# A change to a kernel

A Trainium2 kernel in Tile for eight cores. Each change is traced through the code before it is run; then its result is given, and at the end why.

## The inputs

From the reference program:

~~~python
kernel_name = 'mk_metaformer_d1_conv_nhwc256_r2_977fab'
~~~

The reference program's inputs, by name, type and shape, before any split over the cores:

~~~text
x: bfloat16 [4, 32, 32, 128]
L0_conv_w_offset: bfloat16 [3, 3, 128, 27]
L0_conv_b_offset: bfloat16 [27]
L0_conv_filt: bfloat16 [128, 128, 3, 3]
L0_ffn_gate_w: bfloat16 [128, 8]
L0_ffn_gate_b: bfloat16 [8]
L0_ffn_W1: bfloat16 [8, 128, 256]
L0_ffn_b1: bfloat16 [8, 256]
L0_ffn_W2: bfloat16 [8, 256, 128]
L0_ffn_b2: bfloat16 [8, 128]
~~~

## The kernel

This version passes the check below.

~~~python
import numpy as np
import concourse.bass as bass
from concourse import mybir
F32 = mybir.dt.float32
BF16 = mybir.dt.bfloat16
F16 = mybir.dt.float16
ALU = mybir.AluOpType
ACT = mybir.ActivationFunctionType
CORES = 8
TILES = 4
CHUNKS = 6
E = 8
def input_shard_spec():
    return {"x": (("core_a", "core_b"), None, None, None)}
def kernel(tc, ins, outs):
    nc = tc.nc
    out = outs[0]
    x = ins["x"].rearrange("b h w c -> (b h w) c")
    p = np.arange(128)
    a, w = p // 32, p % 32
    base = np.zeros((128, 27), np.float32)
    base[:, 0:9] = (a + 2)[:, None]
    base[:, 9:18] = w[:, None] + (np.arange(9) % 3)[None, :] - 1
    tie = np.tile(-1e-6 * np.arange(8, dtype=np.float32), (128, 1))
    const_np = np.concatenate(
        [
            np.eye(128, dtype=np.float32),
            base,
            np.tile(np.arange(32, dtype=np.float32), (128, 1)),
            tie,
            a[:, None],
            a[:, None] + 4,
            np.ones((128, 1)),
        ],
        axis=1,
    ).astype(np.float32)
    const_dram = nc.inline_tensor(np.ascontiguousarray(const_np), name="const_tab")
    flags_np = np.full((2, CHUNKS + 1), 1e-6, np.float32)
    flags_np[1, CHUNKS] = 16
    flags_np[0, CHUNKS] = 0
    flags_np[0, 0] = 3e38
    flags_np[1, CHUNKS - 1] = 3e38
    flags_dram = nc.inline_tensor(flags_np, name="flag_tab")
    zeros_dram = nc.inline_tensor(np.zeros((1, 1024), np.float32), name="zero_tab")
    with (
        tc.sbuf_pool(name="cst", bufs=1) as cst,
        tc.sbuf_pool(name="wk", bufs=2) as wk,
        tc.sbuf_pool(name="big", bufs=1) as big,
        tc.psum_pool(name="pA", bufs=1) as pA,
        tc.psum_pool(name="pB", bufs=4) as pB,
        tc.psum_pool(name="pO", bufs=1) as pO,
        tc.psum_pool(name="pC", bufs=2) as pC,
    ):
        nc.scalar.preload_act_table(ACT.Gelu)
        pid = nc.sync.partition_id()
        half = pid % 2
        xl = big.tile([128, CHUNKS, 128], BF16, name="xl")
        flags = cst.tile([128, CHUNKS + 1], F32, name="flags")
        cf = cst.tile([128, 198], F32, name="cf")
        woff = cst.tile([128, 9, 27], BF16, name="woff")
        boff = cst.tile([128, 27], BF16, name="boff")
        filt = cst.tile([128, 1152], BF16, name="filt")
        gw = cst.tile([128, 8], BF16, name="gw")
        gbb = cst.tile([128, 8], BF16, name="gbb")
        gwb = cst.tile([128, 8], BF16, name="gwb")
        w1b = cst.tile([128, 8, 256], BF16, name="w1b")
        b2p = cst.tile([128, 128], BF16, name="b2p")
        w1 = cst.tile([128, 8, 256], BF16, name="w1")
        w2 = cst.tile([128, 8, 2, 128], BF16, name="w2")
        warm = cst.tile([128, 512], BF16, name="warm")
        nc.vector.memset(warm[:], 0.5)
        for i in range(16):
            pw = pB.tile([128, 512], F32, name="pw", tag="B")
            nc.tensor.matmul(pw[:], lhsT=warm[:, 0:128], rhs=warm[:], start=True, stop=True)
        nc.scalar.dma_start(out=cf[:], in_=const_dram[:, :])
        nc.sync.dma_start(
            out=xl[:, 1:5, :], in_=x[bass.ds(half * 512, 512), :].rearrange("(j p) c -> p j c", p=128)
        )
        nc.sync.dma_start(
            out=xl[:, 0:6:5, :],
            in_=x[bass.ds(half * 384, 640), :].rearrange("(g p) c -> p g c", p=128)[:, 0:5:4, :],
        )
        nc.sync.dma_start(out=flags[:], in_=flags_dram[bass.ds(half, 1), :].broadcast_to([128, CHUNKS + 1]))
        nc.scalar.dma_start(out=woff[:], in_=ins["L0_conv_w_offset"].rearrange("i j c o -> c (i j) o"))
        nc.scalar.dma_start(
            out=boff[:], in_=ins["L0_conv_b_offset"].rearrange("(a o) -> a o", a=1).broadcast_to([128, 27])
        )
        nc.sync.dma_start(out=filt[:], in_=ins["L0_conv_filt"].rearrange("f c i j -> f (c i j)"))
        nc.sync.dma_start(out=w1[1:128], in_=ins["L0_ffn_W1"][:, 1:128, :].rearrange("e d h -> d e h"))
        nc.sync.dma_start(
            out=w1b[1:128],
            in_=ins["L0_ffn_W1"][:, 0:1, :].rearrange("e a h -> a e h").broadcast_to([127, 8, 256]),
        )
        nc.sync.dma_start(out=w1[0:1], in_=ins["L0_ffn_b1"].rearrange("(a e) h -> a e h", a=1))
        nc.sync.dma_start(
            out=w1b[0:1].rearrange("a e h -> a (e h)"), in_=zeros_dram[:, :].bitcast(BF16)
        )
        nc.sync.dma_start(out=gw[:], in_=ins["L0_ffn_gate_w"][:, :])
        nc.sync.dma_start(out=gwb[:], in_=ins["L0_ffn_gate_w"][0:1, :].broadcast_to([128, 8]))
        nc.sync.dma_start(
            out=gbb[:], in_=ins["L0_ffn_gate_b"].rearrange("(a o) -> a o", a=1).broadcast_to([128, 8])
        )
        nc.gpsimd.memset(b2p[:], 0.0)
        nc.sync.dma_start(out=b2p[0:8, :], in_=ins["L0_ffn_b2"][:, :])
        nc.sync.dma_start(out=w2[:], in_=ins["L0_ffn_W2"].rearrange("e (k h) d -> h e k d", k=2))
        ident = cst.tile([128, 128], F16, name="ident")
        identb = cst.tile([128, 128], BF16, name="identb")
        basec = cst.tile([128, 27], F32, name="basec")
        mhalf = cst.tile([128, 8], F32, name="mhalf")
        iota = cf[:, 155:187]
        lo_y, hi_y, ones = cf[:, 195:196], cf[:, 196:197], cf[:, 197:198]
        xT = [big.tile([128, CHUNKS, 4, 32], F16, name=f"xT{i}") for i in range(3)]
        xTr = [v[:].rearrange("c j r w -> c (j r) w") for v in xT]
        Z = [[big.tile([128, 3, 128], F16, name=f"Z{ki}_{j}") for j in range(5)] for ki in range(3)]
        filtT = cst.tile([128, 9, 128], F16, name="filtT")
        offA = big.tile([128, TILES, 27], F32, name="offA")
        off = [offA[:, t] for t in range(TILES)]
        mkA = big.tile([128, TILES, 9], F32, name="mkA")
        okA = big.tile([128, TILES, 9], F32, name="okA")
        tres = [big.tile([128, 2, 128], F32, name=f"tres{q}") for q in range(2)]
        res = big.tile([128, TILES, 128], F32, name="res")
        xn2T = [big.tile([128, 2, 128], F16, name=f"xn2T{q}") for q in range(2)]
        xn2s = [big.tile([128, 128], F16, name=f"xn2_{t}") for t in range(TILES)]
        cwp = [big.tile([128, 2, 128], F16, name=f"cwp{q}") for q in range(2)]
        cws = [big.tile([128, 2, 8], F32, name=f"cw{q}") for q in range(2)]
        w1c = cst.tile([128, 8, 256], F16, name="w1c")
        gwc = cst.tile([128, 8], F16, name="gwc")
        gbt = cst.tile([128, 8], F32, name="gbt")
        nc.gpsimd.memset(mhalf[:], -0.5)
        nc.gpsimd.memset(xTr[0][:, :, 0:1], 0.0)
        nc.gpsimd.memset(xTr[2][:, :, 31:32], 0.0)
        nc.gpsimd.tensor_copy(identb[:], cf[:, 0:128])
        GROUPS = [slice(1, 3), slice(3, 5), slice(0, 6, 5)]
        mv = [big.tile([128, 2, 2], F32, name=f"mv{g}") for g in range(3)]
        rs = [big.tile([128, 2], F32, name=f"rs{g}") for g in range(3)]
        nm = [big.tile([128, 2], F32, name=f"nm{g}") for g in range(3)]
        xn = [big.tile([128, 2, 128], F16, name=f"xn{g}") for g in range(3)]
        pxs, sts = [None] * 3, [None] * 3
        def ln_stats(g):
            xg = xl[:, GROUPS[g], :]
            st = wk.tile([128, 2, 6], F32, name="st")
            for i in range(2):
                nc.vector.bn_stats(st[:, i, :], xg[:, i, :])
            sts[g] = st
        def ln_rstd(g):
            for i in range(2):
                nc.vector.bn_aggr(mv[g][:, i, :], sts[g][:, i, :])
            if g < 2:
                nc.vector.tensor_scalar_add(rs[g][:], mv[g][:, :, 1], 1e-6)
            else:
                nc.vector.tensor_tensor(rs[g][:], mv[g][:, :, 1], flags[:, 0:6:5], ALU.add)
            nc.gpsimd.tensor_tensor(rs[g][:], rs[g][:], mhalf[:, 0:2], ALU.pow)
        def ln_norm(g, eng):
            xg = xl[:, GROUPS[g], :]
            nc.vector.scalar_tensor_tensor(nm[g][:], mv[g][:, :, 0], -1.0, rs[g][:], ALU.mult, ALU.mult)
            px = pB.tile([128, 2, 4, 32], F16, name="px", tag="B")
            for i in range(2):
                sc, bi = rs[g][:, i : i + 1], nm[g][:, i : i + 1]
                if eng is nc.scalar and i == 1:
                    nc.scalar.activation(xn[g][:, i, :], xg[:, i, :], ACT.Identity, bias=bi, scale=sc)
                else:
                    nc.vector.tensor_scalar(xn[g][:, i, :], xg[:, i, :], sc, bi, ALU.mult, ALU.add)
            for i in range(2):
                nc.tensor.transpose(px[:, i].rearrange("c r w -> c (r w)"), xn[g][:, i, :], ident[:])
            pxs[g] = px
        def ln_copy(g, copy):
            px, sl = pxs[g], GROUPS[g]
            copy(xT[0][:, sl, :, 1:32], px[:, :, :, 0:31])
            copy(xT[1][:, sl], px[:])
            copy(xT[2][:, sl, :, 0:31], px[:, :, :, 1:32])
        def filt_transposes():
            fv = filt[:].rearrange("f (c k) -> f k c", k=9)
            for g in range(3):
                pt = pB.tile([128, 3, 128], BF16, name="pt", tag="B")
                for k in range(3):
                    nc.tensor.transpose(pt[:, k, :], fv[:, 3 * g + k, :], identb[:])
                nc.scalar.copy(filtT[:, 3 * g : 3 * g + 3, :], pt[:])
        def make_off(t):
            po = pO.tile([128, 27], F32, name="po", tag="O")
            for k in range(9):
                ki, kj = divmod(k, 3)
                r = 4 * t + 3 + ki
                nc.tensor.matmul(
                    po[:],
                    lhsT=xTr[kj][:, r : r + 4, :].rearrange("c r w -> c (r w)"),
                    rhs=woff[:, k, :],
                    start=(k == 0),
                    stop=(k == 8),
                )
            nc.vector.tensor_add(off[t], po[:], basec[:])
            nc.scalar.activation(mkA[:, t], off[t][:, 18:27], ACT.Tanh, scale=0.5)
        def near_mask(t):
            nc.vector.tensor_scalar(okA[:, t], off[t][:, 0:9], lo_y, None, ALU.is_ge)
            nc.vector.scalar_tensor_tensor(okA[:, t], off[t][:, 0:9], hi_y, okA[:, t], ALU.is_le, ALU.mult)
        def make_z(j, ki):
            pz = pB.tile([128, 3, 128], F32, name="pz", tag="B")
            r = 4 * j + 1 + ki
            nc.tensor.matmul(
                pz[:],
                lhsT=xTr[1][:, r : r + 4, :].rearrange("c r w -> c (r w)"),
                rhs=filtT[:, 3 * ki : 3 * ki + 3, :],
                start=True,
                stop=True,
            )
            nc.scalar.copy(Z[ki][j][:], pz[:])
        SEQ = [1, 0, 2, 3]
        SLOT = {t: i % 2 for i, t in enumerate(SEQ)}
        dds = [big.tile([128, 9, 40], F32, name=f"dd{i}") for i in range(2)]
        mks = [big.tile([128, 9], F32, name=f"mk{i}") for i in range(2)]
        hhs = [big.tile([128, 9, 40], F16, name=f"hh{i}") for i in range(2)]
        hys = [big.tile([128, 9, 8, 2], F16, name=f"hy{i}") for i in range(2)]
        def hat_dist(t, eng, ks=slice(0, 9)):
            dd, n = dds[SLOT[t]][:, ks], ks.stop - ks.start
            eng.tensor_tensor(
                dd[:, :, 0:32],
                off[t][:, 9:18][:, ks].unsqueeze(2).to_broadcast([128, n, 32]),
                iota.unsqueeze(1).to_broadcast([128, n, 32]),
                ALU.subtract,
            )
            eng.tensor_tensor(
                dd[:, :, 32:40],
                off[t][:, 0:9][:, ks].unsqueeze(2).to_broadcast([128, n, 8]),
                iota[:, 0:8].unsqueeze(1).to_broadcast([128, n, 8]),
                ALU.subtract,
            )
            nc.scalar.activation(dd, dd, ACT.Abs)
        def hat_mask(t):
            nc.gpsimd.tensor_scalar(mkA[:, t], mkA[:, t], 0.5, 0.5, ALU.mult, ALU.add)
            nc.gpsimd.tensor_tensor(mks[SLOT[t]][:], mkA[:, t], okA[:, t], ALU.mult)
        def hat_weights(t, ks=slice(0, 9)):
            hh, hy, n = hhs[SLOT[t]][:, ks], hys[SLOT[t]][:, ks], ks.stop - ks.start
            nc.vector.tensor_scalar(hh, dds[SLOT[t]][:, ks], 1.0, -1.0, ALU.min, ALU.add)
            nc.vector.tensor_tensor(
                hy,
                hh[:, :, 32:40].unsqueeze(3).to_broadcast([128, n, 8, 2]),
                mks[SLOT[t]][:, ks].unsqueeze(2).unsqueeze(3).to_broadcast([128, n, 8, 2]),
                ALU.mult,
            )
        STEPS = [(t, ki) for t in SEQ for ki in range(3)]
        STs, pss, Ss, pcs = {}, {}, {}, {}
        def products(t, ki):
            hh, hy = hhs[SLOT[t]], hys[SLOT[t]]
            ST = wk.tile([128, 3, 8, 16, 2], F16, name="ST", bufs=4)
            for kj in (2, 0, 1):
                k = 3 * ki + kj
                eng = nc.gpsimd if kj == 2 and ki < 2 and (t, ki) != STEPS[0] else nc.vector
                eng.tensor_tensor(
                    ST[:, kj],
                    hy[:, k].unsqueeze(2).to_broadcast([128, 8, 16, 2]),
                    hh[:, k, 0:32].rearrange("p (a b) -> p a b", b=2).unsqueeze(1).to_broadcast([128, 8, 16, 2]),
                    ALU.mult,
                )
            STs[t, ki] = ST
        def transposes(t, ki):
            ps = pB.tile([128, 3, 2, 128], F16, name="ps", tag="B")
            for kj in range(3):
                for ch in range(2):
                    nc.tensor.transpose(
                        ps[:, kj, ch, :],
                        STs[t, ki][:, kj, 4 * ch : 4 * ch + 4].rearrange("p a b c -> p (a b c)"),
                        ident[:],
                    )
            s = wk.tile([128, 3, 2, 128], F16, name="S", bufs=4)
            if ki < 2:
                nc.scalar.copy(s[:], ps[:])
            else:
                nc.vector.tensor_copy(s[:], ps[:])
            Ss[t, ki] = s
        def gather(t, ki):
            if ki == 0:
                pcs[t] = pO.tile([128, 128], F32, name="pc", tag="O")
            for kj in range(3):
                for ch in range(2):
                    nc.tensor.matmul(
                        pcs[t][:],
                        lhsT=Ss[t, ki][:, kj, ch, :],
                        rhs=Z[ki][t + ch][:, kj, :],
                        start=(ki == 0 and kj == 0 and ch == 0),
                        stop=(ki == 2 and kj == 2 and ch == 1),
                    )
        ln2 = {}
        def residual(t):
            q, i = divmod(t, 2)
            nc.vector.tensor_add(tres[q][:, i, :], pcs[t][:], res[:, t, :])
        def ln2_stats(t):
            q, i = divmod(t, 2)
            tr = tres[q][:, i, :]
            st2 = wk.tile([128, 6], F32, name="st2")
            mv2 = wk.tile([128, 2], F32, name="mv2")
            nc.vector.bn_stats(st2[:], tr)
            nc.vector.bn_aggr(mv2[:], st2[:])
            rs2 = wk.tile([128, 1], F32, name="rs2")
            nc.vector.tensor_scalar_add(rs2[:], mv2[:, 1:2], 1e-5)
            nc.gpsimd.tensor_tensor(rs2[:], rs2[:], mhalf[:, 0:1], ALU.pow)
            ln2[t] = (mv2, rs2)
        def ln2_norm(t):
            q, i = divmod(t, 2)
            mv2, rs2 = ln2[t]
            nm2 = wk.tile([128, 1], F32, name="nm2")
            nc.vector.scalar_tensor_tensor(nm2[:], mv2[:, 0:1], -1.0, rs2[:], ALU.mult, ALU.mult)
            nc.vector.tensor_scalar(
                xn2s[t][:, 1:128], tres[q][:, i, 1:128], rs2[:], nm2[:], ALU.mult, ALU.add
            )
        def ln2_transpose(t):
            q, i = divmod(t, 2)
            pt2 = pA.tile([128, 128], F16, name="pt2", tag="A")
            nc.tensor.transpose(pt2[:], xn2s[t][:], ident[:])
            nc.scalar.copy(xn2T[q][:, i, :], pt2[:])
        lgs = [big.tile([128, 2, 8], F32, name=f"lg{q}") for q in range(2)]
        m8s = [big.tile([128, 2, 8], F32, name=f"m8{q}") for q in range(2)]
        ths = [big.tile([128, 2, 8], F32, name=f"th{q}") for q in range(2)]
        def gate_a(q):
            pg = pA.tile([128, 2, 8], F32, name="pg", tag="A")
            for i in range(2):
                nc.tensor.matmul(pg[:, i, :], lhsT=xn2T[q][:, i, :], rhs=gwc[:], start=True, stop=True)
            lg, m8, th = lgs[q], m8s[q], ths[q]
            nc.vector.tensor_tensor(lg[:], pg[:], gbt[:].unsqueeze(1).to_broadcast([128, 2, 8]), ALU.add)
            for i in range(2):
                nc.vector.max(m8[:, i, :], lg[:, i, :])
            z = wk.tile([128, 2, 8], F32, name="z")
            nc.vector.tensor_tensor(z[:], lg[:], m8[:, :, 0:1].to_broadcast([128, 2, 8]), ALU.subtract)
            nc.scalar.activation(th[:], z[:], ACT.Tanh, scale=0.5)
        def gate_b(q):
            lg, m8, th = lgs[q], m8s[q], ths[q]
            den = wk.tile([128, 2, 8], F32, name="den")
            nc.vector.tensor_scalar(den[:], th[:], -1.0, 1.0, ALU.mult, ALU.add)
            nc.vector.reciprocal(den[:], den[:])
            ex = wk.tile([128, 2, 8], F32, name="ex")
            nc.vector.scalar_tensor_tensor(ex[:], th[:], 1.0, den[:], ALU.add, ALU.mult)
            sm = wk.tile([128, 2], F32, name="sm")
            nc.vector.reduce_sum(sm[:], ex[:], axis=mybir.AxisListType.X)
            nc.vector.reciprocal(sm[:], sm[:])
            sel = wk.tile([128, 2, 8], F32, name="sel")
            for i in range(2):
                nc.vector.tensor_scalar(
                    sel[:, i, :], lg[:, i, :], m8[:, i, 1:2], sm[:, i : i + 1], ALU.is_ge, ALU.mult
                )
            nc.vector.tensor_mul(cws[q][:], sel[:], ex[:])
            nc.gpsimd.tensor_copy(cwp[q][:, :, 0:8], cws[q][:])
        paccs, cwTs = {}, {}
        def expert_bias(q):
            pct = pA.tile([128, 2, 128], F16, name="pct", tag="A")
            for i in range(2):
                nc.tensor.transpose(pct[:, i, :], cwp[q][:, i, :], ident[:])
            cwTs[q] = wk.tile([128, 2, 128], F16, name="cwT")
            nc.vector.tensor_copy(cwTs[q][:], pct[:])
        hs, mines = {}, {}
        def ffn_up(t, g):
            ph = pB.tile([128, 2, 2, 128], F32, name="ph", tag="B")
            for j in range(2):
                for kc in range(2):
                    nc.tensor.matmul(
                        ph[:, j, kc, :],
                        lhsT=w1c[:, 2 * g + j, 128 * kc : 128 * kc + 128],
                        rhs=xn2T[t // 2][:, t % 2, :],
                        start=True,
                        stop=True,
                    )
            h = wk.tile([128, 2, 2, 128], BF16, name="h", bufs=6)
            nc.scalar.activation(h[:], ph[:], ACT.Gelu)
            hs[t, g] = h
        def ffn_down(t, gs):
            q, i = divmod(t, 2)
            n = 2 * len(gs)
            py = pB.tile([128, n, 128], F32, name="py", tag="B")
            for j in range(n):
                h = hs[t, gs[j // 2]]
                for kc in range(2):
                    nc.tensor.matmul(
                        py[:, j, :],
                        lhsT=h[:, j % 2, kc, :],
                        rhs=w2[:, 2 * gs[0] + j, kc, :],
                        start=(kc == 0),
                        stop=(kc == 1),
                    )
            return py
        def ffn_sum(t, gs, last):
            q, i = divmod(t, 2)
            n = 2 * len(gs)
            py = ffn_down(t, gs)
            ys = wk.tile([128, n, 128], F16, name="ys")
            nc.vector.tensor_tensor(
                ys[:], py[:], cws[q][:, i, 2 * gs[0] : 2 * gs[0] + n].unsqueeze(2).to_broadcast([128, n, 128]), ALU.mult
            )
            for j in range(n):
                nc.tensor.matmul(
                    paccs[t][:], lhsT=ident[:], rhs=ys[:, j, :], start=False, stop=(last and j == n - 1)
                )
        def ffn(t):
            q, i = divmod(t, 2)
            mine = big.tile([128, 128], BF16, name=f"mine{t}")
            mines[t] = mine
            ffn_up(t, 0)
            ffn_up(t, 1)
            if t == SEQ[0]:
                expert_bias(0)
            if t == SEQ[2]:
                expert_bias(1)
            paccs[t] = pC.tile([128, 128], F32, name="pacc", tag="C")
            nc.tensor.matmul(paccs[t][:], lhsT=cwTs[q][:, i, :], rhs=b2p[:], start=True, stop=False)
            ffn_sum(t, [0, 1], False)
            ffn_up(t, 2)
            ffn_up(t, 3)
            if t != SEQ[-1]:
                ffn_sum(t, [2, 3], True)
                nc.vector.tensor_add(mine[:], paccs[t][:], tres[q][:, i, :])
            else:
                ffn_sum(t, [2], True)
                acc = wk.tile([128, 128], F32, name="acc")
                nc.vector.tensor_add(acc[:], paccs[t][:], tres[q][:, i, :])
                py = ffn_down(t, [3])
                for j in range(2):
                    nc.vector.scalar_tensor_tensor(
                        (mine if j else acc)[:], py[:, j, :], cws[q][:, i, 6 + j : 7 + j], acc[:], ALU.mult, ALU.add
                    )
        ov = out.rearrange("b h w c -> (b h w) c").rearrange("(r t p) c -> p t r c", r=8, t=TILES, p=128)
        def far_samples():
            bad = big.tile([128, TILES, 9], F32, name="bad")
            nc.vector.tensor_mul(bad[:], mkA[:], okA[:])
            nc.vector.tensor_sub(bad[:], mkA[:], bad[:])
            ya = big.tile([128, TILES, 9], F32, name="ya")
            for t in range(TILES):
                for ki in range(3):
                    nc.vector.tensor_scalar(
                        ya[:, t, 3 * ki : 3 * ki + 3],
                        off[t][:, 3 * ki : 3 * ki + 3],
                        flags[:, CHUNKS : CHUNKS + 1],
                        float(ki - 3 + 4 * t),
                        ALU.add,
                        ALU.add,
                    )
            hxa = big.tile([128, TILES, 9, 32], F16, name="hxa")
            for t in range(TILES):
                dx = wk.tile([128, 9, 32], F32, name="dx")
                nc.vector.tensor_tensor(
                    dx[:],
                    off[t][:, 9:18].unsqueeze(2).to_broadcast([128, 9, 32]),
                    iota.unsqueeze(1).to_broadcast([128, 9, 32]),
                    ALU.subtract,
                )
                nc.scalar.activation(dx[:], dx[:], ACT.Abs)
                nc.vector.tensor_scalar(hxa[:, t], dx[:], 1.0, -1.0, ALU.min, ALU.add)
            with tc.For_i(0, 8) as c:
                xc = wk.tile([128, 128], BF16, name="xc")
                nc.sync.dma_start(out=xc[:], in_=x[bass.ds(c * 128, 128), :])
                stc = wk.tile([128, 6], F32, name="stc")
                mvc = wk.tile([128, 2], F32, name="mvc")
                nc.vector.bn_stats(stc[:], xc[:])
                nc.vector.bn_aggr(mvc[:], stc[:])
                rsc = wk.tile([128, 1], F32, name="rsc")
                nc.vector.tensor_scalar_add(rsc[:], mvc[:, 1:2], 1e-6)
                nc.gpsimd.tensor_tensor(rsc[:], rsc[:], mhalf[:, 0:1], ALU.pow)
                nmc = wk.tile([128, 1], F32, name="nmc")
                nc.vector.scalar_tensor_tensor(nmc[:], mvc[:, 0:1], -1.0, rsc[:], ALU.mult, ALU.mult)
                xnc = wk.tile([128, 128], F16, name="xnc")
                nc.vector.tensor_scalar(xnc[:], xc[:], rsc[:], nmc[:], ALU.mult, ALU.add)
                pxc = pA.tile([128, 128], F16, name="pxc", tag="A")
                nc.tensor.transpose(pxc[:], xnc[:], ident[:])
                xcT = wk.tile([128, 128], F16, name="xcT")
                nc.vector.tensor_copy(xcT[:], pxc[:])
                zc = wk.tile([128, 9, 128], F16, name="zc")
                for ki in range(3):
                    pz = pB.tile([128, 3, 128], F32, name="pzc", tag="B")
                    nc.tensor.matmul(
                        pz[:], lhsT=xcT[:], rhs=filtT[:, 3 * ki : 3 * ki + 3, :], start=True, stop=True
                    )
                    nc.scalar.copy(zc[:, 3 * ki : 3 * ki + 3, :], pz[:])
                for t in range(TILES):
                    dy = wk.tile([128, 9, 4], F32, name="dy")
                    nc.vector.tensor_tensor(
                        dy[:],
                        ya[:, t].unsqueeze(2).to_broadcast([128, 9, 4]),
                        iota[:, 0:4].unsqueeze(1).to_broadcast([128, 9, 4]),
                        ALU.subtract,
                    )
                    nc.scalar.activation(dy[:], dy[:], ACT.Abs)
                    nc.vector.tensor_scalar(dy[:], dy[:], 1.0, -1.0, ALU.min, ALU.add)
                    hyc = wk.tile([128, 9, 4], F16, name="hyc")
                    nc.vector.tensor_tensor(
                        hyc[:], dy[:], bad[:, t].unsqueeze(2).to_broadcast([128, 9, 4]), ALU.mult
                    )
                    pf = pC.tile([128, 128], F32, name="pf", tag="C")
                    for ki in range(3):
                        SF = wk.tile([128, 3, 4, 32], F16, name="SF")
                        for kj in range(3):
                            k = 3 * ki + kj
                            nc.vector.tensor_tensor(
                                SF[:, kj],
                                hyc[:, k].unsqueeze(2).to_broadcast([128, 4, 32]),
                                hxa[:, t, k].unsqueeze(1).to_broadcast([128, 4, 32]),
                                ALU.mult,
                            )
                        psf = pB.tile([128, 3, 128], F16, name="psf", tag="B")
                        for kj in range(3):
                            nc.tensor.transpose(
                                psf[:, kj, :], SF[:, kj].rearrange("p a b -> p (a b)"), ident[:]
                            )
                        sf = wk.tile([128, 3, 128], F16, name="sf")
                        nc.scalar.copy(sf[:], psf[:])
                        for kj in range(3):
                            k = 3 * ki + kj
                            nc.tensor.matmul(
                                pf[:], lhsT=sf[:, kj, :], rhs=zc[:, k, :], start=(k == 0), stop=(k == 8)
                            )
                    nc.vector.tensor_add(res[:, t, :], res[:, t, :], pf[:])
                nc.vector.tensor_scalar_add(ya[:], ya[:], -4.0)
        ENG = mybir.EngineType
        with tc.manual_schedule(engines={ENG.DVE, ENG.Activation, ENG.Pool, ENG.PE}):
            ln_stats(0)
            ln_rstd(0)
            ln_stats(1)
            nc.vector.tensor_copy(ident[:], cf[:, 0:128])
            ln_rstd(1)
            nc.gpsimd.tensor_tensor(basec[:], cf[:, 128:155], boff[:], ALU.add)
            ln_norm(0, nc.scalar)
            ln_copy(0, nc.scalar.copy)
            ln_stats(2)
            ln_norm(1, nc.vector)
            filt_transposes()
            ln_rstd(2)
            ln_copy(1, nc.vector.tensor_copy)
            nc.gpsimd.tensor_copy(res[:], xl[:, 1:5, :])
            ln_norm(2, nc.scalar)
            make_off(1)
            hat_dist(1, nc.vector, slice(0, 3))
            near_mask(1)
            hat_mask(1)
            hat_weights(1, slice(0, 3))
            products(1, 0)
            hat_dist(1, nc.vector, slice(3, 9))
        ln_copy(2, nc.scalar.copy)
        for ki in range(3):
            make_z(1, ki)
            make_z(2, ki)
        hat_weights(1, slice(3, 9))
        make_off(0)
        near_mask(0)
        def ffn_consts():
            tc.keep_in_program_order(nc.gpsimd.tensor_tensor(gbt[:], cf[:, 187:195], gbb[:], ALU.add))
            tc.keep_in_program_order(nc.gpsimd.tensor_tensor(gwc[:], gw[:], gwb[:], ALU.subtract))
            for t in range(TILES):
                nc.gpsimd.memset(xn2s[t][:, 0:1], 1.0)
            for q in range(2):
                nc.gpsimd.memset(cwp[q][:], 0.0)
        def make_w1c(e, eng):
            tc.keep_in_program_order(
                eng.tensor_tensor(w1c[:, e, :], w1[:, e, :], w1b[:, e, :], ALU.subtract)
            )
        cnt = cst.tile([128, 1], F32, name="cnt")
        near = cst.tile([1, 1], mybir.dt.int32, name="near")
        def count_near():
            nc.vector.reduce_sum(cnt[:], okA[:].rearrange("p t k -> p (t k)"), axis=mybir.AxisListType.X)
            pn = pA.tile([1, 1], F32, name="pn", tag="A")
            nc.tensor.matmul(pn[:], lhsT=cnt[:], rhs=ones, start=True, stop=True)
            nc.vector.tensor_copy(near[:], pn[:])
        def step(g):
            t, ki = STEPS[g]
            idx = g // 3
            nxt = SEQ[idx + 1] if idx < 3 else None
            prv = SEQ[idx - 1] if idx else None
            if g + 1 < len(STEPS):
                products(*STEPS[g + 1])
            transposes(t, ki)
            if g:
                gather(*STEPS[g - 1])
            zj = {0: 0, 1: 3, 2: 4}.get(idx)
            if zj is not None:
                make_z(zj, ki)
            if nxt is not None:
                if ki == 0:
                    hat_dist(nxt, nc.gpsimd)
                    hat_mask(nxt)
                if ki == 1:
                    hat_weights(nxt)
            if prv is not None:
                if ki == 1:
                    residual(prv)
                    ln2_stats(prv)
                if ki == 2:
                    ln2_norm(prv)
                    ln2_transpose(prv)
            if g == 2:
                ffn_consts()
            if 1 <= g <= 8:
                make_w1c(g - 1, nc.vector)
        IF_STEP = 3
        for g in range(12):
            if g == IF_STEP:
                inside = nc.values_load(near[:], min_val=0, max_val=128 * 9 * TILES)
                with tc.If(inside < 128 * 9 * TILES):
                    far_samples()
            step(g)
            if g == 0:
                make_off(2)
                make_off(3)
            if g == 1:
                near_mask(2)
                near_mask(3)
                count_near()
            if g == 9:
                gate_a(0)
            if g == 10:
                gate_b(0)
        gather(*STEPS[11])
        residual(3)
        ln2_stats(3)
        ln2_norm(3)
        ln2_transpose(3)
        gate_a(1)
        gate_b(1)
        everys = {t: big.tile([128, CORES, 128], BF16, name=f"every{t}") for t in SEQ}
        with tc.collective(
            replica_groups=[list(range(8))], shared_outs=[everys[t][:] for t in SEQ], sems=TILES
        ) as cc:
            incs = {}
            def receive(k):
                t = SEQ[k]
                cc.wait_inc(cc.sems[k], incs[t], acquire=[everys[t][:]])
                nc.sync.dma_start(out=ov[:, t], in_=everys[t][:])
            for k, t in enumerate(SEQ):
                ffn(t)
                if k:
                    receive(k - 1)
                incs[t] = cc.remote_dma_broadcast_einops(
                    everys[t][:], mines[t][:], remote_sem=cc.sems[k], repeat="R p f -> S p R f"
                )
            receive(3)
~~~

## The check

Each version is built for the chip and then run in the instruction-level simulator with its race detector on. The run must end, and the outputs must be finite and agree with the reference within bounds. A version can fail by a data race, a semaphore race, a deadlock, NaN or inf, wrong values, a read of memory that it has not written, or a refusal by the build. The simulator fills memory that was never written with NaN and refuses most reads of bytes that still belong to an earlier tile. Tile gives a tile its slot at its first write; tiles of one tag take their slots in the order in which the code first writes them, while other ready work may be reordered; a deadlock over slots is found when the kernel is built.

## Change 1, to the kernel above

~~~diff
--- before.py
+++ after.py
@@ -356,7 +356,7 @@
                         start=True,
                         stop=True,
                     )
-            h = wk.tile([128, 2, 2, 128], BF16, name="h", bufs=6)
+            h = wk.tile([128, 2, 2, 128], BF16, name="h", bufs=8)
             nc.scalar.activation(h[:], ph[:], ACT.Gelu)
             hs[t, g] = h
         def ffn_down(t, gs):
@@ -378,7 +378,7 @@
             q, i = divmod(t, 2)
             n = 2 * len(gs)
             py = ffn_down(t, gs)
-            ys = wk.tile([128, n, 128], F16, name="ys")
+            ys = wk.tile([128, n, 128], F16, name="ys", bufs=3)
             nc.vector.tensor_tensor(
                 ys[:], py[:], cws[q][:, i, 2 * gs[0] : 2 * gs[0] + n].unsqueeze(2).to_broadcast([128, n, 128]), ALU.mult
             )
@@ -386,33 +386,6 @@
                 nc.tensor.matmul(
                     paccs[t][:], lhsT=ident[:], rhs=ys[:, j, :], start=False, stop=(last and j == n - 1)
                 )
-        def ffn(t):
-            q, i = divmod(t, 2)
-            mine = big.tile([128, 128], BF16, name=f"mine{t}")
-            mines[t] = mine
-            ffn_up(t, 0)
-            ffn_up(t, 1)
-            if t == SEQ[0]:
-                expert_bias(0)
-            if t == SEQ[2]:
-                expert_bias(1)
-            paccs[t] = pC.tile([128, 128], F32, name="pacc", tag="C")
-            nc.tensor.matmul(paccs[t][:], lhsT=cwTs[q][:, i, :], rhs=b2p[:], start=True, stop=False)
-            ffn_sum(t, [0, 1], False)
-            ffn_up(t, 2)
-            ffn_up(t, 3)
-            if t != SEQ[-1]:
-                ffn_sum(t, [2, 3], True)
-                nc.vector.tensor_add(mine[:], paccs[t][:], tres[q][:, i, :])
-            else:
-                ffn_sum(t, [2], True)
-                acc = wk.tile([128, 128], F32, name="acc")
-                nc.vector.tensor_add(acc[:], paccs[t][:], tres[q][:, i, :])
-                py = ffn_down(t, [3])
-                for j in range(2):
-                    nc.vector.scalar_tensor_tensor(
-                        (mine if j else acc)[:], py[:, j, :], cws[q][:, i, 6 + j : 7 + j], acc[:], ALU.mult, ALU.add
-                    )
         ov = out.rearrange("b h w c -> (b h w) c").rearrange("(r t p) c -> p t r c", r=8, t=TILES, p=128)
         def far_samples():
             bad = big.tile([128, TILES, 9], F32, name="bad")
@@ -515,26 +488,21 @@
             ln_norm(0, nc.scalar)
             ln_copy(0, nc.scalar.copy)
             ln_stats(2)
+            filt_transposes()
             ln_norm(1, nc.vector)
-            filt_transposes()
             ln_rstd(2)
             ln_copy(1, nc.vector.tensor_copy)
             nc.gpsimd.tensor_copy(res[:], xl[:, 1:5, :])
-            ln_norm(2, nc.scalar)
             make_off(1)
             hat_dist(1, nc.vector, slice(0, 3))
+            hat_dist(1, nc.vector, slice(3, 9))
             near_mask(1)
             hat_mask(1)
+            make_z(1, 0)
+            make_z(2, 0)
             hat_weights(1, slice(0, 3))
             products(1, 0)
-            hat_dist(1, nc.vector, slice(3, 9))
-        ln_copy(2, nc.scalar.copy)
-        for ki in range(3):
-            make_z(1, ki)
-            make_z(2, ki)
-        hat_weights(1, slice(3, 9))
-        make_off(0)
-        near_mask(0)
+            hat_weights(1, slice(3, 9))
         def ffn_consts():
             tc.keep_in_program_order(nc.gpsimd.tensor_tensor(gbt[:], cf[:, 187:195], gbb[:], ALU.add))
             tc.keep_in_program_order(nc.gpsimd.tensor_tensor(gwc[:], gw[:], gwb[:], ALU.subtract))
@@ -563,15 +531,33 @@
             transposes(t, ki)
             if g:
                 gather(*STEPS[g - 1])
-            zj = {0: 0, 1: 3, 2: 4}.get(idx)
-            if zj is not None:
-                make_z(zj, ki)
-            if nxt is not None:
-                if ki == 0:
-                    hat_dist(nxt, nc.gpsimd)
-                    hat_mask(nxt)
-                if ki == 1:
-                    hat_weights(nxt)
+            for zj, zk in {
+                0: [(1, 1), (2, 1)],
+                1: [(1, 2), (2, 2), (0, 0)],
+                2: [(0, 1), (0, 2)],
+            }.get(g, [({1: 3, 2: 4}[idx], ki)] if idx in (1, 2) else []):
+                if g == 1 and zj == 0:
+                    make_off(0)
+                    near_mask(0)
+                    hat_dist(0, nc.gpsimd)
+                    hat_mask(0)
+                make_z(zj, zk)
+            if g == 0:
+                ln_norm(2, nc.vector)
+                ln_copy(2, nc.scalar.copy)
+            elif g == 1:
+                make_off(2)
+                make_off(3)
+                hat_weights(0)
+            elif g == 2:
+                near_mask(2)
+                near_mask(3)
+                count_near()
+            elif nxt is not None and ki == 0:
+                hat_dist(nxt, nc.gpsimd)
+                hat_mask(nxt)
+            elif nxt is not None and ki == 1:
+                hat_weights(nxt)
             if prv is not None:
                 if ki == 1:
                     residual(prv)
@@ -579,35 +565,53 @@
                 if ki == 2:
                     ln2_norm(prv)
                     ln2_transpose(prv)
-            if g == 2:
+            if g == 4:
                 ffn_consts()
             if 1 <= g <= 8:
                 make_w1c(g - 1, nc.vector)
-        IF_STEP = 3
+        def ffn_begin(t, gs):
+            for g in gs:
+                ffn_up(t, g)
+        def ffn_first(t):
+            paccs[t] = pC.tile([128, 128], F32, name="pacc", tag="C")
+            nc.tensor.matmul(paccs[t][:], lhsT=cwTs[t // 2][:, t % 2, :], rhs=b2p[:], start=True, stop=False)
+            ffn_sum(t, [0, 1], False)
+        def ffn_end(t):
+            q, i = divmod(t, 2)
+            mine = big.tile([128, 128], BF16, name=f"mine{t}")
+            mines[t] = mine
+            if t != SEQ[-1]:
+                ffn_sum(t, [2, 3], True)
+                nc.vector.tensor_add(mine[:], paccs[t][:], tres[q][:, i, :])
+            else:
+                ffn_sum(t, [2], True)
+                acc = wk.tile([128, 128], F32, name="acc")
+                nc.vector.tensor_add(acc[:], paccs[t][:], tres[q][:, i, :])
+                py = ffn_down(t, [3])
+                for j in range(2):
+                    nc.vector.scalar_tensor_tensor(
+                        (mine if j else acc)[:], py[:, j, :], cws[q][:, i, 6 + j : 7 + j], acc[:], ALU.mult, ALU.add
+                    )
+        IF_STEP = 4
         for g in range(12):
             if g == IF_STEP:
                 inside = nc.values_load(near[:], min_val=0, max_val=128 * 9 * TILES)
                 with tc.If(inside < 128 * 9 * TILES):
                     far_samples()
             step(g)
-            if g == 0:
-                make_off(2)
-                make_off(3)
-            if g == 1:
-                near_mask(2)
-                near_mask(3)
-                count_near()
             if g == 9:
+                ffn_begin(1, [0])
                 gate_a(0)
             if g == 10:
+                ffn_begin(1, [1])
                 gate_b(0)
+                expert_bias(0)
+            if g == 11:
+                ffn_first(1)
+                ffn_begin(1, [2, 3])
         gather(*STEPS[11])
         residual(3)
         ln2_stats(3)
-        ln2_norm(3)
-        ln2_transpose(3)
-        gate_a(1)
-        gate_b(1)
         everys = {t: big.tile([128, CORES, 128], BF16, name=f"every{t}") for t in SEQ}
         with tc.collective(
             replica_groups=[list(range(8))], shared_outs=[everys[t][:] for t in SEQ], sems=TILES
@@ -617,11 +621,34 @@
                 t = SEQ[k]
                 cc.wait_inc(cc.sems[k], incs[t], acquire=[everys[t][:]])
                 nc.sync.dma_start(out=ov[:, t], in_=everys[t][:])
-            for k, t in enumerate(SEQ):
-                ffn(t)
-                if k:
-                    receive(k - 1)
+            def share(k):
+                t = SEQ[k]
                 incs[t] = cc.remote_dma_broadcast_einops(
                     everys[t][:], mines[t][:], remote_sem=cc.sems[k], repeat="R p f -> S p R f"
                 )
+            ffn_end(1)
+            ln2_norm(3)
+            ln2_transpose(3)
+            share(0)
+            ffn_begin(0, [0, 1])
+            gate_a(1)
+            ffn_first(0)
+            gate_b(1)
+            ffn_begin(0, [2, 3])
+            expert_bias(1)
+            ffn_end(0)
+            receive(0)
+            share(1)
+            ffn_begin(2, [0, 1])
+            ffn_first(2)
+            ffn_begin(2, [2, 3])
+            ffn_end(2)
+            receive(1)
+            share(2)
+            ffn_begin(3, [0, 1])
+            ffn_first(3)
+            ffn_begin(3, [2, 3])
+            ffn_end(3)
+            receive(2)
+            share(3)
             receive(3)
~~~

### Trace

1. Hunks in order.
 a. `h` goes from bufs 6 to 8 in `wk`.
 b. `ys` gets bufs=3.
 c. `ffn` is removed. Its parts return later as `ffn_begin`, `ffn_first` and `ffn_end` (tags B and C, `mine`, `acc`).
 d. In the manual block, `filt_transposes` moves ahead of `ln_norm(1)`, `ln_norm(2)` leaves, and `make_z(1,0)`, `make_z(2,0)` and both `hat_dist`/`hat_weights` halves move in. `ln_copy(2)`, the other `make_z` calls, `make_off(0)` and `near_mask(0)` leave the space before the steps.
 e. `step` receives the rest of the `make_z` calls, `make_off(0)`, `near_mask(0)`, `make_off(2)`, `make_off(3)`, `ln_norm(2)` and `count_near` (tags B, O, A; `off`, `okA`, `near`).
 f. `ffn_consts` moves from g=2 to g=4 and `IF_STEP` from 3 to 4. FFN pieces enter steps 9 to 11.
 g. The collective body interleaves `ffn_*`, `gate_*`, `share` and `receive`.

2. Hunks a and b. One `h` is 2*2*128 bf16 = 1 KiB per partition, so two more add 2 KiB. `ys` with n=4 is 4*128*2 B = 1 KiB, so one more adds 1 KiB. Growth is 3 KiB, too small to call for a sum. Are eight `h` slots enough? Tile 1 writes four and tile 0 writes four. Tile 2's first `h` needs tile 1's first back, which `ffn_first(1)` read at g=11. Closed.

3. Manual block, tag B with 4 slots. First writes run px0, pt, pt, pt, px1, pz(1,0), pz(2,0). px1 takes px0's slot, whose readers are in `ln_copy(0, nc.scalar.copy)`, earlier in the code. pz(1,0) and pz(2,0) take the first two pt slots, freed by `nc.scalar.copy(filtT[...], pt[:])`, also earlier. Rows for `make_z(1,0)` are r=5..8 (chunks 1 and 2), and for `make_z(2,0)` r=9..12 (chunks 2 and 3). Groups 0 and 1 write those chunks. `make_off(1)` reads r=7..12, chunks 1 to 3. None needs group 2. `hat_weights(1, 0:3)` reads `mks`, written by `hat_mask(1)` just before it. Closed.

4. Tag O. The pool is `tc.psum_pool(name="pO", bufs=1)`, and both `po = pO.tile(..., tag="O")` and `pcs[t] = pO.tile(..., tag="O")` use it. One slot thus serves the offset matmuls and the gather accumulator. In the version before, first writes ran po1, po0, po2, po3 (end of g=0), then pc1 in step 1, so every `po` was finished before the first `pc`.

5. The new order of first writes to tag O, by hand:
 - manual block: po1, freed by `nc.vector.tensor_add(off[t], po[:], basec[:])`.
 - g=0: `if g:` skips the gather, and the `make_z` list is (1,1), (2,1). There is no O tile.
 - g=1: `gather(*STEPS[g - 1])` is `gather(1,0)`, so `pcs[1]` is created and first written with `start=True`. Only then comes the loop over [(1,2), (2,2), (0,0)]. At zj=0 it calls `make_off(0)`, whose first matmul writes po0. After the loop, `make_off(2)` and `make_off(3)` write po2 and po3.
 So the order is po1, pc1, po0, po2, po3. The question is when pc1 frees the single slot.

6. Life of pc1. `gather(1,1)` runs in step 2 and `gather(1,2)` in step 3. The only reader is `residual(1)`: `nc.vector.tensor_add(tres[q][:, i, :], pcs[t][:], res[:, t, :])`. It is called when `prv == 1` and `ki == 1`, which is g=4 (idx=1, STEPS[4]=(0,1)). po0 can therefore take the slot only after `residual(1)` of step 4.

7. Could that merely delay things, with other ready work moving ahead? The gathers for tile 1 need Z[.][1], Z[.][2] and S(1,0..2). Those come from `make_z(1,0)`, `(2,0)` in the manual block, `make_z(1,1)`, `(2,1)` in step 0, `make_z(1,2)`, `(2,2)` in step 1 before `make_off(0)`, and `transposes(1,0)`, `(1,1)`, `(1,2)` in steps 0 to 2. None needs `off[0]`. Up to the last gather the wait could be met, so the remaining matter is what precedes `residual(1)`.

8. What precedes `residual(1)`. At g=4, before `step(4)`, the code executes `inside = nc.values_load(near[:], ...)` and `with tc.If(...)` around `far_samples()`. The chain behind `near` is:
 - `near` is written in `count_near` from `pn`, which comes from `cnt`.
 - `cnt` is `reduce_sum` over all of `okA`, tiles 0 to 3.
 - `okA[:, 0]`, `okA[:, 2]` and `okA[:, 3]` come from `near_mask`, which reads `off[0]`, `off[2]` and `off[3]`.
 - those are written from po0, po2 and po3, which need pc1's slot.
 Hence the If cannot be decided until pc1 is released.

9. Could `residual(1)` be scheduled ahead of the If? It reads `res[:, 1, :]`. `far_samples` writes that with `nc.vector.tensor_add(res[:, t, :], res[:, t, :], pf[:])` for t in 0..3, earlier in program order. The read must follow the write, so it cannot pass the block. `far_samples` also reads `off[t]`, `mkA` and `okA` for every tile, a second tie to po0, po2 and po3. The cycle is: po0 waits for pc1's slot; pc1's release waits for `residual(1)`; `residual(1)` waits for the If; the If waits for `near`; `near` waits for po0. No step can start first.

10. Could po0 be written before pc1? Tiles of a tag are first written in code order, and the gather call stands above the loop holding `make_off(0)`. No second slot exists either: pA 1, pB 4, pO 1 and pC 2 already make the eight 2 KiB banks that the Trainium skill's PSUM page gives each partition. The cycle stands.

11. Remaining places, briefly. `ffn_consts` at g=4 writes `xn2s[t][:, 0:1]` before `ln2_transpose(1)` at g=5, `gbt` and `gwc` before `gate_a(0)` at g=9, and `cwp` before `gate_b(0)` at g=10. `make_w1c` runs for g=1..8, so all eight experts are ready before `ffn_up(1,0)` at g=9. `cwTs[0]` is made at g=10, before `ffn_first(1)` at g=11. `ln2_norm(3)` follows `ln2_stats(3)`, and `share(0)` follows `ffn_end(1)`, which writes `mines[1]`. Each `share(k)` sets `incs` before `receive(k)`. No separate fault shows there.

12. Weighing: step 9 gives a certain circular wait over the single slot of tag O, independent of timing and of whether far samples occur. A slot deadlock is found when the kernel is built, before any value or race can be seen. The forecast is a deadlock, caused by moving `make_off(0)`, `make_off(2)` and `make_off(3)` behind the first gather while the If still stands ahead of `residual(1)`.

Verdict before the run: it deadlocks (chance of passing: 3 in 100).

### Result

The version deadlocked.

~~~text
concourse.bass_interp.DeadlockException: Deadlock detected!
Tile po_406 (needed by I-407, InstMatmult from kernel.py::183) is waiting for a slot of tag 'O' of pool 'pO' (bufs=1); all of that tag's slots are held by pc_393.
If the tiles on a line above must be live at the same time, raise bufs= for their tag or give some of them another tag.
Core 0, ins I-408, InstMatmult from kernel.py::183 deadlocked waiting for instruction I-407, InstMatmult from kernel.py::183 to start in instruction I-408
Core 0, ins I-409, InstMatmult from kernel.py::183 deadlocked waiting for instruction I-408, InstMatmult from kernel.py::183 to start in instruction I-409
Core 0, ins I-416, InstTensorTensor from kernel.py::190 deadlocked waiting for instruction I-415, InstMatmult from kernel.py::183 to complete in instruction I-416
Core 0, ins I-417, InstActivation from kernel.py::191 deadlocked waiting for instruction I-416, InstTensorTensor from concourse/ke
~~~

## Trying a fix

Step 9 found this cycle: `po_406`, needed by I-407, waits for the single slot of tag 'O' held by `pc_393`. A repair must free `po` from that slot while keeping the new order; `pA` already exists, and its other tiles need no `pc` released ahead of `near`.

~~~diff
--- before.py
+++ after.py
@@ -177,5 +177,5 @@
                 nc.scalar.copy(filtT[:, 3 * g : 3 * g + 3, :], pt[:])
         def make_off(t):
-            po = pO.tile([128, 27], F32, name="po", tag="O")
+            po = pA.tile([128, 27], F32, name="po", tag="A")
             for k in range(9):
                 ki, kj = divmod(k, 3)
~~~

Tag A now starts po1, po0, po2, po3, `pn`, then `pxc` in the If and `pt2` at g=5. Each `po` is freed by its `tensor_add`, so `near` no longer needs `pc` released. A `po` is 108 bytes per partition, and the bank total stays eight. The new risk is the wider sharing of tag A; the larger one is a fault in the moved FFN or collective pieces that the deadlock hid. Neither shows in a recount. Chance of passing: 84 in 100.

The patched version passed the check.

The run confirms that giving `po` the tag A slot removes the circular wait, and that no second fault shows in the simulator; the patched version was not run on a chip. The patch cures the fault and keeps every move of the change. It gives up little: `po` now shares one slot with `pn`, `pxc`, `pt2`, `pg` and `pct`. Tag C of `pC` is another place the code offers.

## Why change 1 failed

The rule that decides the case comes from the check: tiles of one tag are first written in code order, so with bufs=1 a later tile waits until the tile before it is released. Before the change, all four `make_off` calls stood ahead of the first gather. Each `po` was drained by its `tensor_add` before `pcs[1]` took the slot, and `near` never depended on the release of a `pc`.

On a chip. The build stops while the instructions are being ordered, so no program exists and nothing reaches a chip.

The trace in hindsight. The deciding step is 5, which lists the first writes of tag O; steps 6 to 9, which close the cycle, hold as well, and step 10 rightly rules out another order.

Step 1d is false in "both `hat_dist`/`hat_weights` halves move in": both `hat_dist` halves and the first `hat_weights` half already stood in the manual block. Only `hat_weights(1, slice(3, 9))` came in; the second `hat_dist` moved earlier. Nothing rests on this.

The recounts hold: r=5..8, 9..12 and 7..12; eight `h` slots; 1+4+1+2=8 PSUM banks; `STEPS[4]`=(0,1). Step 11 names no second fault, and the patched version bears out the other moves taken together, in the simulator.

To carry over. When calls are reordered around tiles that share a one-slot tag, list that tag's first writes in code order and check that no release depends, by any path (here through an If and its loaded condition), on a tile later in the list.
